# A change to a kernel

A Trainium2 kernel in raw Bass for eight cores. Each change is traced through the code before it is run; then its result is given, and at the end why.

## The inputs

From the reference program:

~~~python
kernel_name = 'mk_seq_postln_d1_jaxref_1024_0453b4'
def setup_inputs(seed: int = 0):
    np.random.seed(seed)
    _w = jnp.asarray
    def _L0_attn_setup():
        import jax, jax.numpy as jnp
        import numpy as np
        D_MODEL = 1024
        N_HEADS = 16
        D_LATENT = 256
        HEAD_DIM = D_MODEL // N_HEADS
        def apply_rope(x):
            B, T, H, D = x.shape
            inv_freq = 1.0 / 10000.0 ** (jnp.arange(0, D, 2, dtype=jnp.float32) / D)
            t = jnp.arange(T, dtype=jnp.float32)
            freqs = t[:, None] * inv_freq[None, :]
            sin_f = jnp.sin(freqs)[None, :, None, :]
            cos_f = jnp.cos(freqs)[None, :, None, :]
            x1, x2 = jnp.split(x, 2, axis=-1)
            return jnp.concatenate([x1 * cos_f - x2 * sin_f, x1 * sin_f + x2 * cos_f], axis=-1)
        key = jax.random.key(seed)
        ks = jax.random.split(key, 10)
        B, T = (4, 4096)
        s = lambda fan_in: 1.0 / np.sqrt(fan_in)
        return {'x': jax.random.normal(ks[0], (B, T, D_MODEL), dtype=jnp.float32), 'Wq': jax.random.normal(ks[1], (D_MODEL, D_MODEL), dtype=jnp.float32) * s(D_MODEL), 'bq': jnp.zeros((D_MODEL,), jnp.float32), 'Wdown': jax.random.normal(ks[2], (D_MODEL, D_LATENT), dtype=jnp.float32) * s(D_MODEL), 'bdown': jnp.zeros((D_LATENT,), jnp.float32), 'Wup': jax.random.normal(ks[3], (D_LATENT, 2 * D_MODEL), dtype=jnp.float32) * s(D_LATENT), 'bup': jnp.zeros((2 * D_MODEL,), jnp.float32), 'Wout': jax.random.normal(ks[4], (D_MODEL, D_MODEL), dtype=jnp.float32) * s(D_MODEL), 'bout': jnp.zeros((D_MODEL,), jnp.float32)}
    _L0_attn_in = _L0_attn_setup()
    def _L0_ffn_setup():
        import jax, jax.numpy as jnp
        import numpy as np
        DIM = 1024
        HIDDEN = 3072
        SCALE = 1.0 / 127.0
        def _dequant(w_int, dtype):
            return w_int.astype(dtype) * jnp.asarray(SCALE, dtype)
        key = jax.random.key(seed)
        k_x, k_g, k_u, k_d = jax.random.split(key, 4)
        x = jax.random.normal(k_x, (4, 2048, DIM), dtype=jnp.float32)
        w_gate = jax.random.randint(k_g, (HIDDEN, DIM), -127, 128, dtype=jnp.int32)
        w_up = jax.random.randint(k_u, (HIDDEN, DIM), -127, 128, dtype=jnp.int32)
        w_down = jax.random.randint(k_d, (DIM, HIDDEN), -127, 128, dtype=jnp.int32)
        return {'x': x, 'w_gate': w_gate, 'w_up': w_up, 'w_down': w_down}
    _L0_ffn_in = _L0_ffn_setup()
    _d = {
        "L0_attn_x": _L0_attn_in["x"],
        "L0_attn_Wq": _L0_attn_in["Wq"],
        "L0_attn_bq": _L0_attn_in["bq"],
        "L0_attn_Wdown": _L0_attn_in["Wdown"],
        "L0_attn_bdown": _L0_attn_in["bdown"],
        "L0_attn_Wup": _L0_attn_in["Wup"],
        "L0_attn_bup": _L0_attn_in["bup"],
        "L0_attn_Wout": _L0_attn_in["Wout"],
        "L0_attn_bout": _L0_attn_in["bout"],
        "L0_ffn_w_gate": _L0_ffn_in["w_gate"],
        "L0_ffn_w_up": _L0_ffn_in["w_up"],
        "L0_ffn_w_down": _L0_ffn_in["w_down"],
    }
    _x0 = _d["L0_attn_x"]
    _d["L0_attn_x"] = jax.random.normal(jax.random.fold_in(jax.random.key(seed), 1), (4, 8192, 1024), dtype=_x0.dtype)
    del _x0
    return _d
~~~

## The kernel

This version passes the check below. Parts that the changes do not touch are left out, as marked.

~~~python
import contextlib
import itertools
import numpy as np
import ml_dtypes
import concourse.bass as bass
import concourse.mybir as mybir
from concourse.bass_utils import run_bass_kernel_spmd
F32 = mybir.dt.float32
BF16 = mybir.dt.bfloat16
I32 = mybir.dt.int32
AF = mybir.ActivationFunctionType
ALU = mybir.AluOpType
AX = mybir.AxisListType
NCORES = 8
D = 1024
NH = 16
HD = 64
DL = 256
FF = 3072
TPC = 4096
ST = 512
NST = TPC // ST
NCH = TPC // 128
NB = 4
NM = FF // 128
EPS = 1e-5
SCL_FF = 1.0 / (127.0 * 127.0)
VALUES = [f"V{m}{n}" for m in range(4) for n in range(2)]
FIRST = [f"Q{j}" for j in range(8)] + ["L0", "L1"] + VALUES + [f"K{j}" for j in range(8)]
PART = {
# ... lines 31 to 35 left out
LEAD = 5
NQ = NM // 2
PRODUCTS = [
# ... lines 39 to 46 left out
WSUMS = [("A21", "A22", "add"), ("A11", "A22", "add"), ("A12", "A22", "subtract"), ("A11", "A12", "add"),
         ("A21", "A11", "subtract")]
XSUMS = [("B12", "B22", "subtract"), ("B11", "B22", "add"), ("B21", "B22", "add"), ("B21", "B11", "subtract"),
         ("B11", "B12", "add")]
WORDER = [q for q in range(NQ) if 2 * q > LEAD] + [q for q in range(NQ) if 2 * q <= LEAD]
NREP = NM - 2 * NQ + 2 * sum(2 * q <= LEAD for q in range(NQ))
def on_act(u):
    return {"L": 1, "V": 0, "Q": 2, "K": 2}[u[0]]
def build_units():
    units = [(0, u) for u in FIRST]
    span = {}
    for s in range(1, NST):
        for c in range(4):
            for part in range(2):
                a = len(units)
                units += [(s, u) for u in PART[c, part]]
                span[s - 1, c, part] = (a, len(units))
    act = list(itertools.accumulate(on_act(u) for _, u in units))
    dve = list(itertools.accumulate(u[0] == "V" for _, u in units))
    return units, span, act, dve
def build_nc():
    nc = bass.Bass("TRN2", target_bir_lowering=False)
    xt_d = nc.dram_tensor("xt", [NST, 128, 8 * ST], F32, kind="ExternalInput")
    xr_d = nc.dram_tensor("xr", [TPC, D], F32, kind="ExternalInput")
    wq_d = nc.dram_tensor("wq", [128, 8192], F32, kind="ExternalInput")
    wd_d = nc.dram_tensor("wd", [128, 2048], F32, kind="ExternalInput")
    wupk_d = nc.dram_tensor("wupk", [128, 2048], F32, kind="ExternalInput")
    wupv_d = nc.dram_tensor("wupv", [128, 2048], F32, kind="ExternalInput")
    wout_d = nc.dram_tensor("wout", [128, 8192], F32, kind="ExternalInput")
    wgu_d = nc.dram_tensor("wgu", [NM, 128, 2048], I32, kind="ExternalInput")
    wdn_d = nc.dram_tensor("wdn", [128, NM * 1024], I32, kind="ExternalInput")
    bias_d = nc.dram_tensor("bias", [128, 37], F32, kind="ExternalInput")
    bv_d = nc.dram_tensor("bv", [128, 1024], F32, kind="ExternalInput")
    bo_d = nc.dram_tensor("bo", [128, 1024], F32, kind="ExternalInput")
    odd_d = nc.dram_tensor("odd", [128, 16], I32, kind="ExternalInput")
    y_d = nc.dram_tensor("y", [TPC, D], F32, kind="ExternalOutput")
    v_s = [nc.dram_tensor(f"v_s{i}", [128, 4096], BF16) for i in range(2)]
    x1_s = nc.dram_tensor("x1_s", [TPC, D], BF16)
    wgu_s = nc.dram_tensor("wgu_s", [NM, 128, 2048], BF16)
    wst_s = nc.dram_tensor("wst_s", [NM, 128, 2560], BF16)
    units, span, act_upto, dve_upto = build_units()
    NU = len(units)
# ... lines 89 to 99 left out
    with ctx:
        def sb(name, shape, dt, where=ctx):
            return where.enter_context(nc.sbuf_tensor(name, shape, dt))
        def sem(name):
            return ctx.enter_context(nc.semaphore(name))
# ... lines 105 to 112 left out
        nmr = [sb(f"nmr{i}", [128, 1], F32) for i in range(2)]
        wo_f = sb("wo_f", [128, 8192], F32, stage0)
        wupv_f = sb("wupv_f", [128, 2048], F32, stage0)
        stage0.close()
# ... lines 117 to 119 left out
        x1t0 = sb("x1t0", [128, 8 * 1024], BF16)
        sil = [sb(f"sil{i}", [128, 512], BF16) for i in range(4)]
        th = [sb(f"th{i}", [128, 512], F32) for i in range(2)]
        qh0 = sb("qh0", [128, 4096], BF16, late)
# ... lines 124 to 144 left out
        x1b = [sb(f"x1b{i}", [128, 1024], BF16, late) for i in range(2)]
        bo = sb("bo_sb", [128, 1024], F32, late)
        wq = sb("wq_sb", [128, 8192], BF16, early)
        wd = sb("wd_sb", [128, 2048], BF16, early)
# ... lines 149 to 160 left out
        sums.close()
        gu_part = [[sb(f"gupart{i}{j}", [128, 512], F32, low) for j in range(4)] for i in range(2)]
        pad = sb("pad", [128, 6464 - 6144], BF16, low)
        w7 = w7 + [sb(f"w7{i}", [128, 3584], BF16, low) for i in range(2, 4)]
# ... lines 165 to 168 left out
        sp_ = ctx.enter_context(nc.psum_tensor("sp", [128, 2048], F32))
        pj = [ctx.enter_context(nc.psum_tensor(f"pj{i}", [128, 512], F32)) for i in range(4)]
        c_ld, bv_ld, bo_ld = sem("c_ld"), sem("bv_ld"), sem("bo_ld")
        xt0_ld = [sem(f"xt0_ld{c}") for c in range(4)]
        xt1_ld = [sem(f"xt1_ld{i}") for i in range(2)]
        wd_ld, wk_ld = [sem(f"wd_ld{i}") for i in range(2)], [sem(f"wk_ld{i}") for i in range(2)]
        wq_ld = [sem(f"wq_ld{j}") for j in range(8)]
        wv_ld = [sem(f"wv_ld{i}") for i in range(2)]
        wo_ld = [sem(f"wo_ld{j}") for j in range(8)]
        xt_ld = [sem(f"xt_ld{i}") for i in range(2)]
        xr_ld = [sem(f"xr_ld{i}") for i in range(4)]
        v0_st, v0_ld = sem("v0_st"), sem("v0_ld")
        v_st, v_ld = sem("v_st"), [sem(f"v_ld{i}") for i in range(2)]
        x1_st = [sem(f"x1_st{i}") for i in range(2)]
# ... lines 183 to 196 left out
        dve_res, dve_bn, dve_mv, act_x1 = sem("dve_res"), sem("dve_bn"), sem("dve_mv"), sem("act_x1")
        pool_ve, pool_rs, pool_nm = sem("pool_ve"), sem("pool_rs"), sem("pool_nm")
        pe_gu, act_th, dve_ga, act_sil = sem("pe_gu"), sem("act_th"), sem("dve_ga"), sem("act_sil")
        dve_h, pe_dn, dve_r2, act_y = sem("dve_h"), sem("pe_dn"), sem("dve_r2"), sem("act_y")
        dve_ws, dve_xs, pe_st, act_sn = sem("dve_ws"), sem("dve_xs"), sem("pe_st"), sem("act_sn")
        pool_uw, dve_tt, act_sg = sem("pool_uw"), sem("dve_tt"), sem("act_sg")
        spg = sp_[:, :].rearrange("p (n c t) -> p n c t", n=16, t=2)
        def sync_prog(sp):
            for c in range(4):
                sp.dma_start(xt_f[:, c * 1024:(c + 1) * 1024], xt_d[0, :, c * 1024:(c + 1) * 1024]).then_inc(xt0_ld[c], 16)
            for j in range(8):
                sp.dma_start(wq_f[:, j * 1024:(j + 1) * 1024], wq_d[:, j * 1024:(j + 1) * 1024]).then_inc(wq_ld[j], 16)
            for landed, dst, src in ((wd_ld, wd_f, wd_d), (wv_ld, wupv_f, wupv_d), (wk_ld, wupk_f, wupk_d)):
                for i in range(2):
                    sp.dma_start(dst[:, 1024 * i:1024 * (i + 1)], src[:, 1024 * i:1024 * (i + 1)]).then_inc(landed[i], 16)
                if dst is wd_f:
                    sp.dma_start(bv[:, :], bv_d[:, :]).then_inc(bv_ld, 16)
            for i, dst in enumerate((wd_f, wupk_f)):
                sp.wait_ge(dve_cast, 14 + 4 * i)
                sp.dma_start(dst[:, :], xt_d[1, :, 2048 * i:2048 * (i + 1)]).then_inc(xt1_ld[i], 16)
            for j in range(8):
                sp.dma_start(wo_f[:, j * 1024:(j + 1) * 1024], wout_d[:, j * 1024:(j + 1) * 1024]).then_inc(wo_ld[j], 16)
            sp.dma_start(bo[:, :], bo_d[:, :]).then_inc(bo_ld, 16)
            def rows(j):
                sp.dma_start(xb[j % 4][:, :], xr_d[128 * j:128 * (j + 1), :]).then_inc(xr_ld[j % 4], 16)
            def values_out(s):
                sp.wait_ge(dve_ring, dve_upto[vdone[s]])
                sp.dma_start(v_s[s % 2][:, :], vst[:, :]).then_inc(v_st, 16)
            def values_in(s):
                sp.wait_ge(v_st, 16 * s)
                if s >= 2:
                    sp.wait_ge(pe_av, 8 * (s - 1))
                sp.dma_start(vg[s % 2][:, :].rearrange("p (i e) -> p i e", i=16),
                             bass.AP(v_s[s % 2], 0, [[256, 128], [32768, 16], [1, 256]])).then_inc(v_ld[s % 2], 16)
            def gate_up(n):
                sp.dma_start(wgu[n % 4][:, :], wgu_s[n % NM, :, :]).then_inc(wgu_ld[n % 4], 16)
            def gate_up_next(n):
                if n - 4 < NM:
                    sp.wait_ge(pe_gu, 4 * (n - 3))
                if n >= 4 and (n - 4) // 2 in WORDER[:NQ - NREP // 2] or n - 4 >= NM:
                    sp.wait_ge(dve_ws, 5 * (WORDER.index((n - 4) // 2 % NQ) + 1))
                gate_up(n)
            def seven(j):
                q, up = divmod(j % NM, 2)
                if j >= 4:
                    sp.wait_ge(pe_st, 7 * (j - 3))
                dst = w7[j % 4]
                sp.dma_start(dst[:, 0:2560], wst_s[2 * q + up, :, :]).then_inc(w7_ld[j % 4], 16)
                sp.dma_start(dst[:, 2560:3072], wgu_s[2 * q, :, 1024 * up:1024 * up + 512]).then_inc(w7_ld[j % 4], 16)
                sp.dma_start(dst[:, 3072:3584],
                             wgu_s[2 * q + 1, :, 1024 * up + 512:1024 * up + 1024]).then_inc(w7_ld[j % 4], 16)
            for j in range(4):
                rows(j)
            for k in range(NCH + 3):
                s, c = divmod(k, 4)
                if c == 3 and s + 1 < NST:
                    values_in(s + 1)
                if c == 2 and s + 1 < NST:
                    values_out(s + 1)
                if k >= 3:
                    sp.wait_ge(act_x1, k - 2)
                    sp.dma_start(x1_s[128 * (k - 3):128 * (k - 2), :], x1b[(k - 3) % 2][:, :]).then_inc(
                        x1_st[(k - 3) % 2], 16)
                    if k + 1 < NCH:
                        rows(k + 1)
                if k == NCH - 8:
                    sp.wait_ge(x1_st[0], 16 * 4)
                    sp.wait_ge(x1_st[1], 16 * 4)
                    x1_block(sp, 0)
                if k == NCH - 6:
                    sp.wait_ge(wgu_cv, 16 * NM)
                    for n in range(4):
                        gate_up(n)
                if NCH - 4 <= k <= NCH:
                    n = k - (NCH - 4)
                    if n >= 1:
                        sp.wait_ge(pe_gu, 4 * n)
                        gate_up(n + 3)
            sp.wait_ge(x1_st[0], 16 * (NCH // 2))
            sp.wait_ge(x1_st[1], 16 * (NCH // 2))
            for n in range(3 + LEAD, NM + 4):
                gate_up_next(n)
            for b in range(NB):
# ... lines 280 to 282 left out
                for u in range(8):
# ... lines 284 to 287 left out
                    if n >= 2:
                        y_store(sp, n - 2)
                    if b + 1 < NB and u == 0:
                        if b == 0:
                            for i in range(NM + 4, NM + NREP):
                                gate_up_next(i)
                        else:
                            for j in range(NM * b, NM * b + 4):
                                seven(j)
                    if b + 1 < NB and u < 4:
                        x1_quarter(sp, b + 1, u)
                    if b == 0 and u == 3:
                        sp.wait_ge(ws_st, 16 * NQ)
                        for j in range(4):
# ... lines 302 to 306 left out
        def x1_block(sp, b):
            for q in range(4):
                x1_quarter(sp, b, q)
        def x1_quarter(sp, b, q):
            if b == 1:
                sp.wait_ge(pe_gu, 4 * NM)
            elif b:
                sp.wait_ge(pe_st, 7 * NM * (b - 1))
            t0 = 1024 * b + 256 * q
            sp.dma_start_transpose(
                x1t0[:, :].rearrange("p (c t) -> p c t", c=8)[:, :, 256 * q:256 * q + 256],
                x1_s[t0:t0 + 256, :]).then_inc(x1t_ld, 16)
        def y_store(sp, n):
            sp.wait_ge(act_y, n + 1)
            sp.dma_start(y_d[128 * n:128 * (n + 1), :], yb[n % 3][:, :]).then_inc(y_st[n % 3], 16)
        def gpsimd_prog(gp):
# ... lines 323 to 328 left out
            gp.dma_start(vg[0][:, :].rearrange("p (i e) -> p i e", i=16),
                         bass.AP(v_s[0], 0, [[256, 128], [32768, 16], [1, 256]])).then_inc(v0_ld, 16)
            gp.wait_ge(c_ld, 32)
            def norm(j):
                gp.wait_ge(dve_mv, j + 1)
                if j >= 2:
                    if j - 2 < NCH:
                        gp.wait_ge(act_x1, j - 1)
                    else:
                        gp.wait_ge(act_y, j - 1 - NCH)
                gp.tensor_scalar_add(ve[j % 2][:, :], mv[j % 2][:, 1:2], EPS).then_inc(pool_ve, 1)
# ... lines 340 to 344 left out
            def weight_sums_out(i):
                gp.wait_ge(dve_ws, 5 * (i + 1))
                gp.dma_start(wst_s[2 * WORDER[i]:2 * WORDER[i] + 2, :, :].rearrange("m p e -> p m e"),
                             ws[:, :].rearrange("p (m e) -> p m e", m=2)).then_inc(ws_st, 16)
            for k in range(NCH + 3):
                s, c = divmod(k, 4)
                if k < NCH and c == 0 and s + 2 < NST:
                    gp.wait_ge(pe_ring, xdone[s] + 1)
                    gp.dma_start(xt[s % 2][:, :], xt_d[s + 2, :, :]).then_inc(xt_ld[s % 2], 16)
                if 2 <= k < 2 + NM:
                    gp.dma_start(wgu_s[k - 2, :, :], wgu_d[k - 2, :, :]).then_inc(wgu_cv, 16)
                if 1 <= k <= NCH:
                    j = k - 1
                    if j == 0:
                        gp.wait_ge(bo_ld, 16)
                    gp.wait_ge(xr_ld[j % 4], 16 * (j // 4 + 1))
                    if k < NCH:
                        gp.wait_ge(act_pk, 4 * k + 1)
                    gp.tensor_add(xb[j % 4][:, :], xb[j % 4][:, :], bo[:, :]).then_inc(pool_xb, 1)
                if k < NCH:
                    gp.wait_ge(dve_wz, k + 1)
                    if k >= 2:
                        gp.wait_ge(dve_pt, k - 1)
                    gp.tensor_mul(
                        pr[k % 2][:, :].rearrange("p (n t g) -> p n t g", n=16, t=2),
                        ex[k % 2][:, :].rearrange("p (n g) -> p n g", n=16).unsqueeze(2).broadcast_to([128, 16, 2, 16]),
                        wz[k % 2][:, :].rearrange("p (n t) -> p n t", n=16).unsqueeze(3).broadcast_to([128, 16, 2, 16]),
                    ).then_inc(pool_pr, 1)
                if k >= 3:
                    norm(k - 3)
            gp.wait_ge(pe_o, 2 * NCH)
            gp.wait_ge(act_x1, NCH)
            gp.wait_ge(x1_st[0], 16 * (NCH // 2))
            gp.wait_ge(x1_st[1], 16 * (NCH // 2))
            for i in range(12):
                gp.wait_ge(pe_gu, 4 * (LEAD + i))
                gp.dma_start(wdn[:, 2048 * i:2048 * (i + 1)], wdn_d[:, 2048 * i:2048 * (i + 1)]).then_inc(wdn_ld, 16)
                if i >= 12 - (NQ - NREP // 2):
                    weight_sums_out(i - 12 + NQ - NREP // 2)
            for i in range(NQ - NREP // 2, NQ):
                weight_sums_out(i)
            for b in range(NB):
                if b:
                    for j in range(max(NM * (b - 1), 0), NM * b):
                        p3, p2, p1, p0 = gu_part[j % 2]
                        gp.wait_ge(act_sn, 3 * j + 2)
                        gp.tensor_sub(p0[:, :], p3[:, :], p2[:, :]).then_inc(pool_uw, 1)
                        gp.wait_ge(act_sn, 3 * j + 3)
                        gp.wait_ge(pool_uw, 2 * j + 1)
                        gp.tensor_add(p0[:, :], p1[:, :], p0[:, :]).then_inc(pool_uw, 1)
                for j in range(NCH + 8 * b, NCH + 8 * b + 8):
                    norm(j)
        banks = [[sp_[:, 512 * i:512 * (i + 1)] for i in range(4)], [p[:, :] for p in pj]]
        def tensor_prog(pe):
            def unit(n):
                s, u = units[n]
                out = pj[n % 4]
                if n >= 4:
                    pe.wait_ge(act_ring, act_upto[n - 4])
                    if dve_upto[n - 4]:
                        pe.wait_ge(dve_ring, dve_upto[n - 4])
                if u == "L0" and s == 1:
                    pe.wait_ge(dve_cast, 22)
                elif u == "L0" and s:
                    pe.wait_ge(xt_ld[s % 2], 16 * (s // 2))
                if u[0] == "L":
# ... lines 411 to 416 left out
                elif u[0] == "V":
# ... lines 418 to 421 left out
                    for c in range(2):
                        mm = pe.matmul(out[:, :], lat[:, c * ST + m * 128:c * ST + (m + 1) * 128],
                                       wupv[:, c * 1024 + half * 512:c * 1024 + (half + 1) * 512],
                                       start=(c == 0), stop=(c == 1))
                else:
                    j, nc_ = int(u[1]), 8 if u[0] == "Q" else 2
                    w, src = (wq, xt[s % 2]) if u[0] == "Q" else (wupk, lat)
                    if s == 0:
                        pe.wait_ge(dve_cast, 5 + j if u[0] == "Q" else 17 + j // 4)
                    if u[0] == "K":
                        pe.wait_ge(act_ring, act_upto[place[s, "L1"]])
# ... lines 433 to 439 left out
                mm.then_inc(pe_ring, 1)
            def gate_up(n, i, bank):
                up, t = divmod(i, 2)
                for c in range(8):
                    mm = pe.matmul(bank[i], wgu[n % 4][:, up * 1024 + c * 128:up * 1024 + (c + 1) * 128],
                                   x1t0[:, c * 1024 + 512 * t:c * 1024 + 512 * (t + 1)],
                                   start=(c == 0), stop=(c == 7))
                mm.then_inc(pe_gu, 1)
            def seven(b, j):
                if j % NM == 0:
                    pe.wait_ge(x1t_ld, 64 * (b + 1))
                    pe.wait_ge(dve_xs, 5 * b)
                pe.wait_ge(w7_ld[j % 4], 48 * (j // 4 + 1))
                w = w7[j % 4]
                x4 = x1t0[:, :].rearrange("p (c z t) -> p c z t", c=8, z=2)
                for i, (a, x, k) in enumerate(PRODUCTS):
                    if i < 4:
                        if j % NM < 2:
                            pe.wait_ge(dve_r2, 16 * (b - 1) + 12 + 4 * (j % 2))
                        else:
                            pe.wait_ge(dve_tt, 6 * (j - 2) + (3, 5, 6, 1)[k])
                    else:
                        pe.wait_ge(act_sn, 3 * j + k + 1)
                    wa = {"A11": 2560, "A22": 3072}[a] if isinstance(a, str) else 512 * a
                    for c in range(4):
                        rhs = (x4[:, c, 0] if x == "B11" else x4[:, 4 + c, 1] if x == "B22"
                               else xs[:, 2048 * x + 512 * c:2048 * x + 512 * (c + 1)])
                        mm = pe.matmul(banks[j % 2][k], w[:, wa + 128 * c:wa + 128 * (c + 1)], rhs,
                                       start=(c == 0), stop=(c == 3))
                    mm.then_inc(pe_st, 1)
            def lead(m, i):
                if m == 0 and i == 0:
                    pe.wait_ge(x1t_ld, 64)
                    pe.wait_ge(act_ring, act_upto[-1])
                    pe.wait_ge(dve_ring, dve_upto[-1])
                if i == 0:
                    pe.wait_ge(wgu_ld[m % 4], 16 * (m // 4 + 1))
                if m:
                    pe.wait_ge(dve_ga if i < 2 else dve_h, 2 * (m - 1) + i % 2 + 1)
                gate_up(m, i, banks[1])
            for n in range(len(FIRST)):
                unit(n)
            for k in range(NCH + 2):
# ... lines 483 to 499 left out
                if (s, c, 0) in span:
                    for n in range(*span[s, c, 0]):
                        unit(n)
                elif k - (NCH - 4) in range(LEAD):
                    for i in range(2):
                        lead(k - (NCH - 4), i)
                if 1 <= k <= NCH:
# ... lines 507 to 511 left out
                    if sj:
                        pe.wait_ge(v_ld[sj % 2], 16 * ((sj + 1) // 2))
                    else:
                        pe.wait_ge(v0_ld, 16)
                    pe.wait_ge(dve_z, 4 * (j + 1))
                    if j >= 1:
# ... lines 518 to 544 left out
                if (s, c, 1) in span:
                    for n in range(*span[s, c, 1]):
                        unit(n)
                elif k - (NCH - 4) in range(LEAD):
                    for i in range(2, 4):
                        lead(k - (NCH - 4), i)
            pe.wait_ge(act_ot, 2 * NCH)
            pe.wait_ge(dve_res, 2 * NCH)
            for b in range(NB):
                for m in range(LEAD, NM if b == 0 else 0):
                    pe.wait_ge(wgu_ld[m % 4], 16 * (m // 4 + 1))
                    for i in range(4):
                        up, t = divmod(i, 2)
                        if m >= LEAD + 2:
                            pe.wait_ge(dve_h if up else act_sil, 2 * (m - 2 - (0 if up else LEAD)) + t + 1)
                        elif m == LEAD + 1:
                            pe.wait_ge(dve_h, 2 * LEAD)
                        gate_up(m, i, banks[(m - LEAD) % 2])
                for j in range(max(NM * (b - 1), 0), NM * b):
                    seven(b, j)
                if b == 0:
                    pe.wait_ge(wdn_ld, 16 * 12)
                pe.wait_ge(dve_h, 2 * NM * (b + 1))
                for u in range(8):
                    for i in range(2):
                        n = 16 * b + 2 * u + i
                        if u >= 4:
                            pe.wait_ge(dve_r2, n - 7)
                        for e in range(NM):
                            mm = pe.matmul(banks[u // 2 % 2][(2 * u + i) % 4],
                                           h[:, e * 1024 + 128 * u:e * 1024 + 128 * (u + 1)],
                                           wdn[:, e * 1024 + 512 * i:e * 1024 + 512 * (i + 1)],
                                           start=(e == 0), stop=(e == NM - 1))
                        mm.then_inc(pe_dn, 1)
        def head_of(buf, par, j):
            return buf[:, :].rearrange("p (m e) -> p m e", e=32)[:, :, 16 * par + 2 * j:16 * par + 2 * j + 2]
        def head_in(bank, par):
            return bank[:, 256 * par:256 * (par + 1)].rearrange("p (m e) -> p m e", e=2)
        def scalar_prog(act):
            act.preload_act_table(AF.Exp)
            act.dma_start(bias[:, :], bias_d[:, :]).then_inc(c_ld, 16)
            act.dma_start(odd[:, :], odd_d[:, :]).then_inc(c_ld, 16)
            act.wait_ge(c_ld, 32)
            def unit(n):
                s, u = units[n]
                if u[0] == "V":
                    return
                act.wait_ge(pe_ring, n + 1)
                if u[0] == "L":
                    m = int(u[1])
                    if s and m == 0:
                        act.wait_ge(pe_ring, max(done[s - 1], vdone[s - 1]) + 1)
                    act.activation(lat[:, m * ST:(m + 1) * ST], pj[n % 4][:, :], AF.Identity,
                                   bias=bl[:, m:m + 1]).then_inc(act_ring, 1)
                    return
                j = int(u[1])
                if j == 0 and s >= 2:
                    act.wait_ge(pe_s, 4 * (s - 1))
                buf, b_ = (kh, bk) if u[0] == "K" else (qh, bq)
                for par in range(2):
                    act.activation(head_of(buf[s % 2], par, j), head_in(pj[n % 4], par), AF.Identity,
                                   bias=b_[:, 8 * par + j:8 * par + j + 1]).then_inc(act_ring, 1)
            def x1(j):
                act.wait_ge(pool_nm, j + 1)
                if j >= 2:
                    act.wait_ge(x1_st[j % 2], 16 * (j // 2))
                act.activation(x1b[j % 2][:, :], xb[j % 4][:, :], AF.Identity, bias=nmr[j % 2][:, :],
                               scale=rstd[j % 2][:, :]).then_inc(act_x1, 1)
            def tanh(m, t):
                act.wait_ge(pe_gu, 4 * m + t + 1)
                if m:
                    act.wait_ge(dve_h, 2 * (m - 1) + t + 1)
                act.activation(th[t][:, :], banks[1][t], AF.Tanh, scale=0.5 / 127.0).then_inc(act_th, 1)
            for n in range(len(FIRST)):
                unit(n)
            for k in range(NCH + 3):
                s, c = divmod(k, 4)
                part = [n for n in range(*span[s, c, 0])] if (s, c, 0) in span else []
                if k < NCH:
                    act.wait_ge(pe_s, k + 1)
# ... lines 625 to 637 left out
                    for n in part:
                        if n not in first:
                            unit(n)
                if k - (NCH - 4) in range(LEAD):
                    for t in range(2):
                        tanh(k - (NCH - 4), t)
# ... lines 644 to 651 left out
                            sp_[:, 1024 + 512 * hf:1024 + 512 * (hf + 1)].rearrange("p (m j e) -> p m j e", j=8, e=2),
                            AF.Copy).then_inc(act_ot, 1)
                if k < 2:
                    for j in range(4 * k, 4 * k + 4):
                        act.wait_ge(wo_ld[j], 16)
                        act.activation(wout[:, j * 1024:(j + 1) * 1024], wo_f[:, j * 1024:(j + 1) * 1024],
                                       AF.Copy).then_inc(act_cast, 1)
                if k >= 3 and c != 3:
                    x1(k - 3)
                if (s, c, 1) in span:
                    for n in range(*span[s, c, 1]):
                        unit(n)
                if k >= 3 and c == 3:
                    x1(k - 3)
            act.preload_act_table(AF.Silu)
            def snap(j, i):
                if j % 2:
                    act.wait_ge(dve_h, 2 * NM + 2 * (j - 1))
                if j < 2 and i == 0:
                    act.wait_ge(ws_st, 16 * NQ)
                act.wait_ge(pe_st, 7 * j + i + 1)
                act.activation(gu_part[j % 2][i][:, :], banks[j % 2][i], AF.Copy).then_inc(act_sn, 1)
            def silu(j, i):
                q = j // 2
                if q:
                    act.wait_ge(dve_h, 2 * NM + 4 * (q - 1) + i + 1)
                else:
                    act.wait_ge(dve_h, 2 * NM)
                act.wait_ge(dve_tt, 6 * j + (2, 4, 5, 6)[i])
                act.activation(sil[i][:, :], gu_part[0][i][:, :], AF.Silu, scale=1.0 / 127.0).then_inc(act_sg, 1)
            for b in range(NB):
                for m in range(LEAD, NM if b == 0 else 0):
                    for t in range(2):
                        act.wait_ge(pe_gu, 4 * m + t + 1)
                        if m >= LEAD + 2:
                            act.wait_ge(dve_h, 2 * (m - 2) + t + 1)
                        act.activation(sil[2 * (m % 2) + t][:, :], banks[(m - LEAD) % 2][t], AF.Silu,
                                       scale=1.0 / 127.0).then_inc(act_sil, 1)
                for j in range(max(NM * (b - 1), 0), NM * b, 2):
                    for i in range(3):
                        snap(j, i)
                    for i in range(4):
                        silu(j, i)
                    for i in range(3):
                        snap(j + 1, i)
                for u in range(8):
                    j = NCH + 8 * b + u
                    n = 8 * b + u
                    act.wait_ge(pool_nm, j + 1)
                    act.activation(yb[n % 3][:, :], yb[n % 3][:, :], AF.Identity, bias=nmr[j % 2][:, :],
                                   scale=rstd[j % 2][:, :]).then_inc(act_y, 1)
        def vector_prog(v):
            pieces = ([(xt0_ld[c], xt[0], xt_f, c * 1024, (c + 1) * 1024) for c in range(4)]
                      + [(wq_ld[j], wq, wq_f, 1024 * j, 1024 * (j + 1)) for j in range(8)]
                      + [(wd_ld[i], wd, wd_f, 1024 * i, 1024 * (i + 1)) for i in range(2)]
                      + [(wv_ld[i], wupv, wupv_f, 1024 * i, 1024 * (i + 1)) for i in range(2)]
                      + [(wk_ld[i], wupk, wupk_f, 1024 * i, 1024 * (i + 1)) for i in range(2)])
            for landed, dst, src, a, b in pieces:
                v.wait_ge(landed, 16)
                v.tensor_copy(dst[:, a:b], src[:, a:b]).then_inc(dve_cast, 1)
            v.wait_ge(c_ld, 32)
            v.wait_ge(bv_ld, 16)
            def unit(n):
                s, u = units[n]
                if u[0] != "V":
                    return
                m, half = int(u[1]), int(u[2])
                if s and m == 0 and half == 0:
                    if s == 1:
                        v.wait_ge(v0_st, 16)
                    else:
                        v.wait_ge(v_st, 16 * (s - 1))
                v.wait_ge(pe_ring, n + 1)
# ... lines 725 to 728 left out
            def norm(j, src):
                for i in range(2):
                    v.wait_ge(dve_res if j < NCH else dve_r2, 2 * (j % NCH) + i + 1)
                    if j >= 2:
                        v.wait_ge(dve_mv, j - 1)
                    v.bn_stats(st6[j % 2][:, 6 * i:6 * i + 6], src[:, 512 * i:512 * (i + 1)]).then_inc(dve_bn, 1)
                v.wait_ge(dve_bn, 2 * j + 2)
                if j >= 2:
                    v.wait_ge(pool_nm, j - 1)
                v.bn_aggr(mv[j % 2][:, :], st6[j % 2][:, :]).then_inc(dve_mv, 1)
            def lead(m, t):
                v.wait_ge(act_th, 2 * m + t + 1)
                v.scalar_tensor_tensor(th[t][:, :], th[t][:, :], 1.0, banks[1][t], ALU.add, ALU.mult).then_inc(dve_ga, 1)
                v.wait_ge(dve_ga, 2 * m + t + 1)
                v.wait_ge(pe_gu, 4 * m + 2 + t + 1)
                if m == 0:
                    v.wait_ge(pe_s, NCH - 4)
                v.scalar_tensor_tensor(h[:, m * 1024 + 512 * t:m * 1024 + 512 * (t + 1)], th[t][:, :], 0.5 / 127.0,
                                       banks[1][2 + t], ALU.mult, ALU.mult).then_inc(dve_h, 1)
            for n in range(len(FIRST)):
                unit(n)
# ... lines 750 to 755 left out
            for k in range(NCH + 3):
# ... lines 757 to 791 left out
                for n in range(2):
# ... lines 793 to 798 left out
                    if k < NCH:
# ... lines 800 to 802 left out
                        for q in range(2 * n, 2 * n + 2):
                            v.tensor_copy(
                                zb[i][32 * q:32 * q + 32, :].rearrange("p (n e) -> p n e", n=16)[:, :, 32 * q:32 * q + 32],
                                pt[i][32 * q:32 * q + 32, :].rearrange("p (n e) -> p n e", n=16)).then_inc(dve_z, 1)
                if k - (NCH - 4) in range(LEAD):
                    for t in range(2):
                        lead(k - (NCH - 4), t)
# ... lines 810 to 817 left out
            def weight_sums(i):
                q = WORDER[i]
                n = 2 * q + (NM if i >= NQ - NREP // 2 else 0)
                for r in range(2):
                    v.wait_ge(wgu_ld[(n + r) % 4], 16 * ((n + r) // 4 + 1))
                if i:
                    v.wait_ge(ws_st, 16 * i)
                a = [wgu[(n + r) % 4][:, :].rearrange("p (m f e) -> p m f e", m=2, f=2) for r in range(2)]
                quarter = {"A11": a[0][:, :, 0], "A12": a[0][:, :, 1], "A21": a[1][:, :, 0], "A22": a[1][:, :, 1]}
                for r, (x, y, op) in enumerate(WSUMS):
                    v.tensor_tensor(ws[:, :].rearrange("p (m r e) -> p m r e", m=2, r=5)[:, :, r], quarter[x], quarter[y],
                                    ALU.add if op == "add" else ALU.subtract).then_inc(dve_ws, 1)
            def x_sums(b):
                v.wait_ge(x1t_ld, 64 * (b + 1))
                x4 = x1t0[:, :].rearrange("p (f c z t) -> p f c z t", f=2, c=4, z=2)
                quarter = {f"B{f + 1}{z + 1}": x4[:, f, :, z] for f in range(2) for z in range(2)}
                for r, (x, y, op) in enumerate(XSUMS):
                    v.tensor_tensor(xs[:, 2048 * r:2048 * (r + 1)].rearrange("p (c t) -> p c t", c=4), quarter[x],
                                    quarter[y], ALU.add if op == "add" else ALU.subtract).then_inc(dve_xs, 1)
            def quarters(j):
                p3, p2, p1, p0 = gu_part[j % 2]
                m5, m4, m6, m7 = banks[j % 2]
                v.wait_ge(pool_uw, 2 * j + 2)
                v.wait_ge(pe_st, 7 * j + 4)
                v.tensor_add(p1[:, :], m7, p1[:, :]).then_inc(dve_tt, 1)
                v.wait_ge(pe_st, 7 * j + 5)
                v.tensor_add(p3[:, :], m5, p3[:, :]).then_inc(dve_tt, 1)
                v.wait_ge(dve_tt, 6 * j + 1)
                v.tensor_sub(p1[:, :], p1[:, :], m5).then_inc(dve_tt, 1)
                v.wait_ge(pe_st, 7 * j + 6)
                v.tensor_add(p2[:, :], m4, p2[:, :]).then_inc(dve_tt, 1)
                v.wait_ge(dve_tt, 6 * j + 3)
                v.tensor_add(p1[:, :], m4, p1[:, :]).then_inc(dve_tt, 1)
                v.wait_ge(pe_st, 7 * j + 7)
                v.tensor_add(p0[:, :], m6, p0[:, :]).then_inc(dve_tt, 1)
            def hidden(j, i):
                q = j // 2 % NQ
                row, t = ((0, 1), (1, 0), (0, 0), (1, 1))[i]
                v.wait_ge(act_sg, 2 * (j - 1) + i + 1)
                a = (2 * q + row) * 1024 + 512 * t
                v.tensor_mul(h[:, a:a + 512], sil[i][:, :], gu_part[1][i][:, :]).then_inc(dve_h, 1)
            for b in range(NB):
                if b:
                    v.wait_ge(pe_dn, 16 * b)
                for m in range(LEAD, NM if b == 0 else 0):
                    for t in range(2):
                        v.wait_ge(act_sil, 2 * (m - LEAD) + t + 1)
                        v.wait_ge(pe_gu, 4 * m + 2 + t + 1)
                        v.tensor_mul(h[:, m * 1024 + 512 * t:m * 1024 + 512 * (t + 1)], sil[2 * (m % 2) + t][:, :],
                                     banks[(m - LEAD) % 2][2 + t]).then_inc(dve_h, 1)
                    if m % 2 and m // 2 in WORDER[:NQ - NREP // 2]:
                        weight_sums(WORDER.index(m // 2))
                for j in range(max(NM * (b - 1), 0), NM * b, 2):
                    quarters(j)
                    quarters(j + 1)
                    v.wait_ge(dve_tt, 6 * (j + 2))
                    for i in range(4):
                        hidden(j + 1, i)
                for u in range(8):
                    n = 8 * b + u
                    if b == 0 and u < NREP // 2:
                        weight_sums(NQ - NREP // 2 + u)
                    if b + 1 < NB and u == 7:
                        x_sums(b + 1)
                    v.wait_ge(x1r_ld[n % 3], 16 * (n // 3 + 1))
                    if n >= 3:
                        v.wait_ge(y_st[n % 3], 16 * (n // 3))
                    for i in range(2):
                        v.wait_ge(pe_dn, 2 * n + i + 1)
                        v.scalar_tensor_tensor(yb[n % 3][:, 512 * i:512 * (i + 1)], banks[u // 2 % 2][(2 * u + i) % 4],
                                               SCL_FF, x1r[n % 3][:, 512 * i:512 * (i + 1)], ALU.mult,
                                               ALU.add).then_inc(dve_r2, 1)
# ... lines 890 to 898 left out
def _lhsT_pieces(W):
    K, M = W.shape
    kc, mt = K // 128, M // 128
    return np.ascontiguousarray(
        W.reshape(kc, 128, mt, 128).transpose(1, 2, 0, 3).reshape(128, mt * kc * 128))
def _rhs_pieces(W):
    K, N = W.shape
    return np.ascontiguousarray(W.reshape(K // 128, 128, N).transpose(1, 0, 2).reshape(128, K // 128 * N))
def kernel(L0_attn_x, L0_attn_Wq, L0_attn_bq, L0_attn_Wdown, L0_attn_bdown,
# ... lines 908 to 916 left out
    Wo = np.asarray(L0_attn_Wout, dtype=np.float32)
    bo = np.asarray(L0_attn_bout, dtype=np.float32)
    wg = np.asarray(L0_ffn_w_gate, dtype=np.int32)
    wu = np.asarray(L0_ffn_w_up, dtype=np.int32)
# ... lines 921 to 941 left out
    common = dict(
        wq=_lhsT_pieces(Wq), wd=_lhsT_pieces(Wd), wupk=_lhsT_pieces(wk), wupv=_rhs_pieces(wv),
        wout=_rhs_pieces(Wo), wgu=wgu, wdn=_rhs_pieces(np.ascontiguousarray(wdn.T)),
        bias=bias, bv=np.ascontiguousarray(np.tile(bv[None, :], (128, 1))),
        bo=np.ascontiguousarray(np.tile(bo[None, :], (128, 1))), odd=odd,
# ... lines 947 to 962 left out
~~~

## The check

Each version is built for the chip and then run in the instruction-level simulator with its race detector on. The run must end, and the outputs must be finite and agree with the reference within bounds. A version can fail by a data race, a semaphore race, a deadlock, NaN or inf, wrong values, a read of memory that it has not written, or a refusal by the build. The simulator fills memory that was never written with NaN and refuses most reads of bytes that still belong to an earlier tile.

## Change 1, to the kernel above

~~~diff
--- before.py
+++ after.py
@@ -214,9 +214,10 @@
             for i, dst in enumerate((wd_f, wupk_f)):
                 sp.wait_ge(dve_cast, 14 + 4 * i)
                 sp.dma_start(dst[:, :], xt_d[1, :, 2048 * i:2048 * (i + 1)]).then_inc(xt1_ld[i], 16)
-            for j in range(8):
-                sp.dma_start(wo_f[:, j * 1024:(j + 1) * 1024], wout_d[:, j * 1024:(j + 1) * 1024]).then_inc(wo_ld[j], 16)
-            sp.dma_start(bo[:, :], bo_d[:, :]).then_inc(bo_ld, 16)
+            def output_weights(a, b):
+                for j in range(a, b):
+                    sp.dma_start(wo_f[:, j * 1024:(j + 1) * 1024],
+                                 wout_d[:, j * 1024:(j + 1) * 1024]).then_inc(wo_ld[j], 16)
             def rows(j):
                 sp.dma_start(xb[j % 4][:, :], xr_d[128 * j:128 * (j + 1), :]).then_inc(xr_ld[j % 4], 16)
             def values_out(s):
@@ -245,7 +246,12 @@
                 sp.dma_start(dst[:, 2560:3072], wgu_s[2 * q, :, 1024 * up:1024 * up + 512]).then_inc(w7_ld[j % 4], 16)
                 sp.dma_start(dst[:, 3072:3584],
                              wgu_s[2 * q + 1, :, 1024 * up + 512:1024 * up + 1024]).then_inc(w7_ld[j % 4], 16)
-            for j in range(4):
+            output_weights(0, 4)
+            sp.wait_ge(v0_ld, 16)
+            sp.dma_start(bo[:, :], bo_d[:, :]).then_inc(bo_ld, 16)
+            rows(0)
+            output_weights(4, 8)
+            for j in range(1, 4):
                 rows(j)
             for k in range(NCH + 3):
                 s, c = divmod(k, 4)
@@ -377,7 +383,7 @@
             gp.wait_ge(x1_st[0], 16 * (NCH // 2))
             gp.wait_ge(x1_st[1], 16 * (NCH // 2))
             for i in range(12):
-                gp.wait_ge(pe_gu, 4 * (LEAD + i))
+                gp.wait_ge(pe_gu, 4 * (LEAD + 2 * i // 3))
                 gp.dma_start(wdn[:, 2048 * i:2048 * (i + 1)], wdn_d[:, 2048 * i:2048 * (i + 1)]).then_inc(wdn_ld, 16)
                 if i >= 12 - (NQ - NREP // 2):
                     weight_sums_out(i - 12 + NQ - NREP // 2)
@@ -457,7 +463,10 @@
                         if j % NM < 2:
                             pe.wait_ge(dve_r2, 16 * (b - 1) + 12 + 4 * (j % 2))
                         else:
-                            pe.wait_ge(dve_tt, 6 * (j - 2) + (3, 5, 6, 1)[k])
+                            if j % 2:
+                                pe.wait_ge(dve_h, 2 * NM + 2 * (j - 3) + (1, 2, 4, 3)[k])
+                            else:
+                                pe.wait_ge(dve_tt, 6 * (j - 2) + (3, 5, 6, 1)[k])
                     else:
                         pe.wait_ge(act_sn, 3 * j + k + 1)
                     wa = {"A11": 2560, "A22": 3072}[a] if isinstance(a, str) else 512 * a
@@ -564,13 +573,19 @@
                     seven(b, j)
                 if b == 0:
                     pe.wait_ge(wdn_ld, 16 * 12)
-                pe.wait_ge(dve_h, 2 * NM * (b + 1))
+                if b:
+                    pe.wait_ge(dve_h, 2 * NM * (b + 1) - 4)
+                    pe.wait_ge(dve_tt, 6 * (NM * b - 1))
+                else:
+                    pe.wait_ge(dve_h, 2 * NM)
                 for u in range(8):
                     for i in range(2):
                         n = 16 * b + 2 * u + i
                         if u >= 4:
                             pe.wait_ge(dve_r2, n - 7)
                         for e in range(NM):
+                            if b and u == 0 and i == 0 and e == NM - 2:
+                                pe.wait_ge(dve_h, 2 * NM * (b + 1))
                             mm = pe.matmul(banks[u // 2 % 2][(2 * u + i) % 4],
                                            h[:, e * 1024 + 128 * u:e * 1024 + 128 * (u + 1)],
                                            wdn[:, e * 1024 + 512 * i:e * 1024 + 512 * (i + 1)],
@@ -669,6 +684,8 @@
                     act.wait_ge(dve_h, 2 * NM + 2 * (j - 1))
                 if j < 2 and i == 0:
                     act.wait_ge(ws_st, 16 * NQ)
+                if j % 2 == 0 and j:
+                    act.wait_ge(act_sg, 2 * j)
                 act.wait_ge(pe_st, 7 * j + i + 1)
                 act.activation(gu_part[j % 2][i][:, :], banks[j % 2][i], AF.Copy).then_inc(act_sn, 1)
             def silu(j, i):
@@ -677,7 +694,7 @@
                     act.wait_ge(dve_h, 2 * NM + 4 * (q - 1) + i + 1)
                 else:
                     act.wait_ge(dve_h, 2 * NM)
-                act.wait_ge(dve_tt, 6 * j + (2, 4, 5, 6)[i])
+                act.wait_ge(dve_tt, 6 * j + (3, 5, 4, 6)[i])
                 act.activation(sil[i][:, :], gu_part[0][i][:, :], AF.Silu, scale=1.0 / 127.0).then_inc(act_sg, 1)
             for b in range(NB):
                 for m in range(LEAD, NM if b == 0 else 0):
@@ -690,10 +707,10 @@
                 for j in range(max(NM * (b - 1), 0), NM * b, 2):
                     for i in range(3):
                         snap(j, i)
+                    for i in range(3):
+                        snap(j + 1, i)
                     for i in range(4):
                         silu(j, i)
-                    for i in range(3):
-                        snap(j + 1, i)
                 for u in range(8):
                     j = NCH + 8 * b + u
                     n = 8 * b + u
@@ -837,25 +854,27 @@
             def quarters(j):
                 p3, p2, p1, p0 = gu_part[j % 2]
                 m5, m4, m6, m7 = banks[j % 2]
+                q11, q12, q21, q22 = (m7, m5, m4, m6) if j % 2 else (p1[:, :], p3[:, :], p2[:, :], p0[:, :])
+                v.wait_ge(act_sn, 3 * j + 3)
                 v.wait_ge(pool_uw, 2 * j + 2)
                 v.wait_ge(pe_st, 7 * j + 4)
                 v.tensor_add(p1[:, :], m7, p1[:, :]).then_inc(dve_tt, 1)
+                v.wait_ge(dve_tt, 6 * j + 1)
                 v.wait_ge(pe_st, 7 * j + 5)
-                v.tensor_add(p3[:, :], m5, p3[:, :]).then_inc(dve_tt, 1)
-                v.wait_ge(dve_tt, 6 * j + 1)
                 v.tensor_sub(p1[:, :], p1[:, :], m5).then_inc(dve_tt, 1)
+                v.tensor_add(q12, m5, p3[:, :]).then_inc(dve_tt, 1)
+                v.wait_ge(dve_tt, 6 * j + 2)
                 v.wait_ge(pe_st, 7 * j + 6)
-                v.tensor_add(p2[:, :], m4, p2[:, :]).then_inc(dve_tt, 1)
-                v.wait_ge(dve_tt, 6 * j + 3)
-                v.tensor_add(p1[:, :], m4, p1[:, :]).then_inc(dve_tt, 1)
+                v.tensor_add(q11, m4, p1[:, :]).then_inc(dve_tt, 1)
+                v.tensor_add(q21, m4, p2[:, :]).then_inc(dve_tt, 1)
                 v.wait_ge(pe_st, 7 * j + 7)
-                v.tensor_add(p0[:, :], m6, p0[:, :]).then_inc(dve_tt, 1)
+                v.tensor_add(q22, m6, p0[:, :]).then_inc(dve_tt, 1)
             def hidden(j, i):
                 q = j // 2 % NQ
                 row, t = ((0, 1), (1, 0), (0, 0), (1, 1))[i]
                 v.wait_ge(act_sg, 2 * (j - 1) + i + 1)
                 a = (2 * q + row) * 1024 + 512 * t
-                v.tensor_mul(h[:, a:a + 512], sil[i][:, :], gu_part[1][i][:, :]).then_inc(dve_h, 1)
+                v.tensor_mul(h[:, a:a + 512], sil[i][:, :], banks[1][(0, 1, 3, 2)[i]]).then_inc(dve_h, 1)
             for b in range(NB):
                 if b:
                     v.wait_ge(pe_dn, 16 * b)
~~~

### Trace

1. Hunks in order.
- sync_prog: the `wo_f` loads become `output_weights(a, b)`, and `bo` moves later.
- sync_prog: the order is now wo 0-3, `wait_ge(v0_ld, 16)`, `bo`, row 0, wo 4-7, rows 1-3.
- gpsimd_prog: the `wdn` pacing changes from `LEAD + i` to `LEAD + 2 * i // 3`.
- PE `seven`: odd j frees its banks by `dve_h` instead of `dve_tt`.
- PE down projection, for b ≥ 1: starts at `dve_h` minus 4 plus a `dve_tt` wait, with the full `dve_h` wait at e = 22.
- ACT `snap`: an `act_sg` wait for even j.
- ACT `silu`: constants (3,5,4,6).
- ACT: `snap(j + 1)` moves before `silu(j)`.
- DVE `quarters`/`hidden`: reordered sums; odd j leaves its results in PSUM `banks[1]`.

2. Does the `v0_ld` wait on SP close a cycle? `v0_ld` gets its 16 from the Pool load of `vg[0]`, which is issued before Pool's k loop. It needs the V units of block 0. Those need xt, wq, wd and wupv, all issued by SP before the new wait. ACT first needs `wo_ld` at k = 0, after all FIRST units, and Pool first needs `bo_ld` at k = 1. Some of Pool's lines before that load are left out, so their waits are not judged. `bo` and the rows only land later than before, and each reader still waits on `bo_ld`, `xr_ld` or `wo_ld[j]`.

3. Does `wdn` arrive too early? i = 0 waits `pe_gu` 20 as before, i = 1 now 20, i = 2 now 24, i = 11 now 48 (was 64). Before the loop stand `pe_o` 2*NCH, `act_x1` NCH and both full `x1_st` waits, which end the attention buffers' use. The PE reads `wdn` only after `wdn_ld` 192. The exact overlay of `wdn` is left out; no printed line ties a later slice to a later gate-up. With NREP = 6, the sums go out from i = 3; `weight_sums_out(0)` waits `dve_ws` 5, which follows m = 7 and needs no `wdn`. No cycle shows.

4. `quarters`, increments 6j+1 to 6j+6:
- +1: p1 = m7 + p1
- +2: p1 = p1 - m5
- +3: q12 = m5 + p3
- +4: q11 = m4 + p1
- +5: q21 = m4 + p2
- +6: q22 = m6 + p0

The read of p1 at +2 follows a wait on +1, and that at +4 a wait on +2. The sums equal the old ones: m7+p1-m5+m4, m5+p3, m4+p2, m6+p0. Pool's reads of p1, p2 and p3 are closed by `pool_uw` 2j+2, and ACT's snaps by the new `act_sn` 3j+3.

5. Are the even consumers right? `gu_part[0]` is p3, p2, p1, p0, which hold q12 (+3), q21 (+5), q11 (+4), q22 (+6). `silu` waits (3,5,4,6). The even PE reuse waits (3,5,6,1): bank 0 (m5) is last read at +3, bank 1 (m4) at +5, bank 2 (m6) at +6, bank 3 (m7) at +1. Each constant fits.

6. Odd j: q11 goes to m7 (bank 3), q12 to m5 (0), q21 to m4 (1), q22 to m6 (2). `hidden` i = 0..3 used p3, p2, p1, p0, thus q12, q21, q11, q22, thus banks 0, 1, 3, 2; the code has `(0, 1, 3, 2)`. Its `v.wait_ge(dve_tt, 6 * (j + 2))` stands before all four, so the read after write is waited for. Every instruction has one PSUM tensor input, and the PSUM writes are fp32, as the Trainium skill's PSUM page requires.

7. Does an odd in-place write race with a neighbour's read? +2 reads m5 and +3 writes m5 with no wait; +4 reads m4 and +5 writes m4. This is write after read on one engine. The VectorE page says the next op does not start until the pipe empties; its warning concerns read after write, and it adds that an op that is not held may start earlier. The kernel before the change also has such a case: `silu(0, i)` reads `gu_part[0][i]` and `snap(2, i)` overwrites it with only ACT's order between them. The write to m7 at +4 comes after the wait for +1. The danger is small but remains the least firmly closed place.

8. PE against odd banks. j = 3 waits `dve_h` 48 + (1,2,4,3)[k]. Hiddens of pair (0, 1) are 49 to 52, reading banks 0, 1, 3, 2, so bank 2 is free at 52 and bank 3 at 51: matches. Middle, j = 27: 96 + the same, pair (24, 25). Last, j = 71: 48 + 136 + ..., pair (68, 69) ends at 188. j % 24 < 2 keeps the `dve_r2` waits. No DVE write meets a PE write of the same j in one bank, since +2 follows `pe_st` 7j+5, +4 follows 7j+6 and +6 follows 7j+7.

9. ACT order. `snap(2, 0)` waits `act_sg` 4, the count after `silu(0, 0..3)`; j = 24 waits 48, likewise full. This also keeps Pool's write of p0 behind `silu`'s read of `gu_part[0][3]`. Odd `snap(3)` waits `dve_h` 52, so `gu_part[1]` has been read. Could the new order lock? `snap(j + 1)` needs PE products that need the previous pair's hiddens, which need the previous pair's `silu`, already past on ACT. `silu(j)` needs `quarters(j)`, which needs snaps of j only. No cycle.

10. Down projection, b = 1: `dve_h` 92 means pairs to q = 10, h slices 0 to 21; e = 22 waits 96. `dve_tt` 6 * 23 = 138 covers quarters of j = 22, the last reader of `banks[0]`, which u = 0 and 1 use. u = 2 takes `banks[1]` after the full 96 has been passed in PE program order. The last hiddens write slices 22 and 23 only, so nothing read early is changed. b = 0 keeps its 48.

11. The riskiest access is the odd in-place PSUM sum, followed by PE reuse of those banks. The reuse is closed by `2 * NM + 2 * (j - 3) + (1, 2, 4, 3)[k]`; the neighbours' write after read has no wait between the two. Residual doubt lies there and in the unseen overlay of `wdn`. The forecast is a pass.

Verdict before the run: it passes the check (chance of passing: 85 in 100).

### Result

The version passed the check.

## Why change 1 passed

A near version failed with a data race:

~~~text
PsumBankConflict: PSUM bank conflict (core 0): PE WRITE(sp) and the earlier Activation READ(sp) both use PSUM bank 0, partitions 0-31, and nothing orders them: the earlier instruction is Activation instruction #585 and engine PE is only synchronized with Activation instructions through #582.
Prior Instruction I-13870 : ACT Activation out=[dt.bfloat16@sil2_set:[[512, 128], [1, 512]]] in=[dt.float32@sp_set:[[2048, 128], [1, 512]], 0, 0.007874015748031496, 0] func=ActivationFunctionType.Silu  update:S[act_sil]++1
[cut]
~~~

From that version to this one:

~~~diff
--- before.py
+++ after.py
@@ -574,5 +574,9 @@
                 if b == 0:
                     pe.wait_ge(wdn_ld, 16 * 12)
-                pe.wait_ge(dve_h, 2 * NM * (b + 1) - 4)
+                if b:
+                    pe.wait_ge(dve_h, 2 * NM * (b + 1) - 4)
+                    pe.wait_ge(dve_tt, 6 * (NM * b - 1))
+                else:
+                    pe.wait_ge(dve_h, 2 * NM)
                 for u in range(8):
                     for i in range(2):
@@ -581,5 +585,5 @@
                             pe.wait_ge(dve_r2, n - 7)
                         for e in range(NM):
-                            if u == 0 and i == 0 and e == NM - 2:
+                            if b and u == 0 and i == 0 and e == NM - 2:
                                 pe.wait_ge(dve_h, 2 * NM * (b + 1))
                             mm = pe.matmul(banks[u // 2 % 2][(2 * u + i) % 4],
@@ -681,4 +685,6 @@
                 if j < 2 and i == 0:
                     act.wait_ge(ws_st, 16 * NQ)
+                if j % 2 == 0 and j:
+                    act.wait_ge(act_sg, 2 * j)
                 act.wait_ge(pe_st, 7 * j + i + 1)
                 act.activation(gu_part[j % 2][i][:, :], banks[j % 2][i], AF.Copy).then_inc(act_sn, 1)
~~~

The easiest place to break is the early start of the down projection, whose first matmul, u = 0, i = 0, e = 0, writes `banks[0][0]`.

At b = 0 the last reader of that bank is ACT's Silu for m = 23, t = 0: (23 - 5) % 2 = 0, output `sil[2]`. The version's `pe.wait_ge(dve_h, 2 * NM)` asks for 48. DVE reaches 48 only after waiting `act_sil` 38, the last Silu, so all readers are done.

The near version asked for 44 at b = 0, which covers m = 0 to 21. Its wait for 48 stood at e = 22, after bank 0 was first written. The message fits: counting the printed Silu order, #582 is m = 21, t = 1, and #585 is m = 23, t = 0 into `sil2`. The rule comes from the message: two engines on one bank need an order. The PSUM page says the chip does not arbitrate such a collision.

For b ≥ 1, `pe.wait_ge(dve_tt, 6 * (NM * b - 1))` covers the quarters through j = 24b - 2, the last readers of `banks[0]`; their `act_sn` wait covers the snaps.

The added `act_sg` wait orders `snap(2)` behind `silu(0)`. No printed message ties to it.

The trace in hindsight. Step 10 decided it, though b = 0 got only "keeps its 48"; that is the line the near run tests. Step 9 rightly recounts the `act_sg` wait (4 at j = 2, 48 at j = 24).

Step 7 is false in "with only ACT's order between them". In the kernel before, `snap(1)` followed `silu(0)`; PE's later products of j = 1 waited on `act_sn`, and `snap(2, i)` waited on `pe_st` from j = 2. That round trip ordered the pair. The change moves `snap(1)` ahead, and the `act_sg` wait replaces it.

The checker accepted the in-place DVE sums of step 7 and the `wdn` pacing of step 3; the chip is not run. Steps 2 and 3 rested partly on left-out lines.

To carry over. When a consumer's start wait is lowered by a few counts, check every loop trip, the first block included, for who last reads the first PSUM bank it writes. When instructions are reordered, check which semaphore chain the old order carried.
